# A change to a kernel

A Trainium2 kernel in raw Bass. Each change is traced through the code before it is run; then its result is given, and at the end why.

## The inputs

From the reference program:

~~~python
kernel_name = 'mk_cond_seq_d2_seqx_r4_830f2a'
~~~

The reference program's inputs, by name, type and shape:

~~~text
x: float32 [8, 512, 256]
cond_256: float32 [8, 64]
L0_cond_attn_gamma_w: float32 [256, 64]
L0_cond_attn_beta_w: float32 [256, 64]
L0_cond_W_q: float32 [256, 256]
L0_cond_W_k: float32 [256, 256]
L0_cond_W_v: float32 [256, 256]
L0_cond_W_o: float32 [256, 256]
L0_cond_attn_alpha_w: float32 [256, 64]
L0_cond_ffn_gamma_w: float32 [256, 64]
L0_cond_ffn_beta_w: float32 [256, 64]
L0_cond_gate_w: float32 [1024, 256]
L0_cond_hidden_w: float32 [1024, 256]
L0_cond_out_w: float32 [256, 1024]
L0_cond_out_b: float32 [256]
L0_cond_ffn_alpha_w: float32 [256, 64]
L1_cond_norm_w: float32 [256, 64]
L1_cond_up_w: float32 [2048, 256]
L1_cond_down_w: float32 [256, 1024]
~~~

## The kernel

This version passes the check below. Parts that the changes do not touch are left out, as marked.

~~~python
from contextlib import ExitStack
import concourse.bass as bass
from concourse import mybir
F32 = mybir.dt.float32
F32R = mybir.dt.float32r
F16 = mybir.dt.float16
BF16 = mybir.dt.bfloat16
ALU = mybir.AluOpType
ACT = mybir.ActivationFunctionType
AX_X = mybir.AxisListType.X
P = 128
EPS = 1e-6
QUANT_EPS = 1e-5
ROUND = 12582912.0
def build(nc, x, cond, w, out):
    B, S, D = x.shape
    C = cond.shape[1]
    F = w["gate_w"].shape[0]
# ... lines 19 to 21 left out
    KD = D // P
    KF = F // P
# ... lines 24 to 30 left out
    NCH = 2 * KF
# ... lines 32 to 34 left out
    T_XT1, T_H1, T_HH1, T_HL1 = 3, 4, 5, 5
# ... lines 36 to 41 left out
    T_OT = T_PV + STEPS + 2
    T_OP = (T_OT + 3, T_OT + 4)
    T_SQ2, T_XN2, T_XT2, T_H2, T_HH2, T_HL2 = [T_OT + n for n in (6, 7, 8, 9, 10, 10)]
    T_GH = [T_OT + 13 + n - (n > 5) for n in range(NCH)]
    T_DOWN = [t + 2 for t in T_GH]
# ... lines 47 to 52 left out
    assert T_DOWN[-1] + 1 < 3 * STEPS
# ... lines 54 to 57 left out
    NSC = 5
# ... lines 59 to 65 left out
    with ExitStack() as ctx:
# ... lines 67 to 80 left out
        wout = [sb(f"wout{i}", [P, KF, D], F32R) for i in range(2)]
        wdown = sb("wdown", [P, KF, D], BF16)
# ... lines 83 to 91 left out
        cur = sb("cur", [P, 2, NSC * KD])
# ... lines 93 to 97 left out
        xr = sb("xr", [P, TT, D])
        x1 = sb("x1", [P, TT, D])
        al = sb("al", [P, 3 * D])
        arow = al[0:B, :]
        obrow = xr[0:B, 0, :]
        xn = sb("xn", [P, TT, D])
        stat = sb("stat", [P, 2, 3, TT])
        h32 = sb("h32", [P, KD, S])
# ... lines 106 to 123 left out
        xt = [t[:, :, :].rearrange("p n t -> p (n t)") for t in (th, ug)]
        xn_flat = xn[:, :, :].rearrange("p t d -> p (t d)")
        rest = xt + [xn_flat[:, 0:S], xn_flat[:, S:2 * S]]
# ... lines 127 to 133 left out
        x1_flat = x1[:, :, :].rearrange("p t d -> p (t d)")
# ... lines 135 to 156 left out
        raw_gh = p32_flat[:, 0:2 * KF * D].rearrange("p (n i) -> p n i", i=D)
        raw_out = p32_flat[:, 2 * KF * D:2 * KF * D + KD * F].rearrange("p (n i) -> p n i", i=F)
        core = ps("core", [P, 4, 512])
        smb = [core[:, n, :] for n in range(2)]
        stb = [core[:, 2 + n, :] for n in range(2)]
        core_flat = core[:, :, :].rearrange("p a b -> p (a b)")
        pvb = ps("pvb", [P, 512])
        gen = [ps(f"gen{i}", [P, 512]) for i in range(3)]
        xt_bank = gen[1][:, 0:KD * P]
        down_bank = gen[1][:, D:2 * D]
        qt_bank = pvb[:, :].bitcast(BF16)
        XT_BANK, QK_BANK, V_BANK, OT_BANK, OP_BANK = (2, 0), (0, 1, 1, 2), (0, 2), (0, 1), (1, 2)
        Y_BANK = 2
        wbank = gen + [pvb]
        first_bank = [smb[0], pvb, smb[1], stb[0], stb[1], smb[0], pvb, smb[1], stb[0], pvb, gen[1], gen[0], gen[2]]
        up_bank = smb
        tern_bank = [smb[n].bitcast(BF16) for n in range(2)]
        def two_banks(b, pair):
            return (0, 2) if b == B - 1 else pair
        def gh_bank(b, n):
            return gen[0] if b == B - 1 else gen[n % 2]
        qkv_bank = [smb[1], stb[0], stb[1]]
        names = """past raw_gate_load raw_hidden_load raw_out_load raw_up0_load raw_up1_load raw_down_load raw_qk_load raw_v_load raw_o_load cond_load cond2_load ob_load ident_set consts_set cond_t cond_tc cw_t cw_tc cw2_t cw2_tc
        tab_mm tab_copy tab2_mm tab2_copy stack_first first_qh first_qm first_kh first_km first_kl qkv_t qkv_hi qkv_lo row_mm row_copy row_ob alpha_stored kones
        wt_t wt_hi wt_lo cur_set cur2_set
        xa_load xr_load al_load sq1 ms1 rs1 xn1 xt1 h32_1 hh1 hl1
# ... lines 183 to 189 stand in the diff
        sq3 ms3 rs3 xn3 xt3 h32_3 hh3 hl3 g_mm v2_mm gelu hmul amax qscale q32_ qi_ q_t q_tc d_mm final
        """.split()
        s = {n: sem(n) for n in names}
        def need(eng, name, per, b, k):
            v = b * per + k
            if isinstance(v, int) and (v <= 0 or b >= B):
                return
            eng.wait_ge(s[name], v)
        def ring(b, m):
            return (b * STEPS + m) % NP_BUF
        def past(eng, b):
            if not isinstance(b, int):
                eng.sem_inc(s["past"], 1)
        def run_pipeline(eng, iteration):
            for i in range(-1, B + 1):
                iteration(i, i >= 1, 0 <= i < B, i + 1 < B)
        def ahead(i, z, z_first, z_later):
            b = 0 if (i, z) == (-1, z_first) else i + 2 if z == z_later else B
            return [b] if b < B else []
        def timeline(i, prev, here, prep):
            there = (prep, here, prev)
            def at(z, t):
                return [i + 1 - t // STEPS] if t % STEPS == z and there[t // STEPS] else []
# ... lines 213 to 222 left out
            def at(lag):
                n = step - lag
                return [(n // TT, n % TT)] if 0 <= n < B * TT else []
# ... lines 226 to 236 left out
        def groups(raw, rows, kchunks, dst):
            tiles = [(r, k) for k in range(kchunks) for r in range(rows)]
            return [([raw(r, k) for r, k in tiles[4 * g:4 * g + 4]],
                     [t[:, :, :].rearrange("p k n -> p (k n)")[:, 512 * g:512 * g + 512] for t in dst])
                    for g in range(len(tiles) // 4)]
# ... lines 242 to 244 left out
        WG = (groups(cols(raw_o), KD, KD, wo)
              + groups(cols(raw_gh), 2 * KF, KD, wgh)
              + groups(cols(raw_out), KD, KF, wout))
        assert len(first_bank) == len(WG)
        WG_UP = groups(lambda r, k: raw_up[r // KF][:, r % KF, k * P:(k + 1) * P], 2 * KF, KD, wup)
# ... lines 250 to 265 left out
        def _(sp):
            def need_sp(name, per, b, k):
                need(sp, name, per, b, k)
                past(sp, b)
# ... lines 270 to 274 left out
            for i, n in enumerate(("gate", "hidden")):
                sp.dma_start(raw_gh[:, KF * i:KF * i + KF, :], w[f"{n}_w"].rearrange("(r p) i -> p r i", p=P)).then_inc(s[f"raw_{n}_load"], 16)
# ... lines 277 to 279 left out
            sp.dma_start(obrow[:, :], w["out_b"].rearrange("(o d) -> o d", o=1).broadcast_to([B, D])).then_inc(s["ob_load"], 16)
            def stack(b, tile):
                for n in range(2):
                    need_sp(f"parts{n}_st", 16 * KD, b, 16 * (tile + 1))
                pieces = ((0, GROUP, "stack_first"), (GROUP, HT, "stack0_ld")) if tile == 0 else ((0, HT, "stack1_ld"),)
                for h0, h1, name in pieces:
                    need_sp("st_mm", 2 * STEPS, b - 1, 4 * (tile * HT + h1))
# ... lines 287 to 310 left out
            def v_load(b, tile):
                need_sp("v_st", 16, b, 16)
                need_sp("pv_mm", NG * KT, b - 1, NG * KT // 2 * (tile + 1))
# ... lines 314 to 316 left out
            def shift(b, g):
                n0, n1 = g * GROUP * TT, (g + 1) * GROUP * TT
                need_sp("shift_c", 4 * NG, b, 4 * (g + 1))
                sp.dma_start(shift_d[bass.ds(b, 1), :, n0:n1, :].rearrange("o n m t -> m (o n) t"), shift3[:, :, :]).then_inc(s["shift_st"], 16)
                need_sp("shift_st", 16 * (H // GROUP), b, 16 * (g + 1))
                need_sp("st_mm", 2 * STEPS, b - 1, 4 * GROUP * (g + 1))
                sp.dma_start(qst[KROWS:KROWS + NPART, g * GROUP:(g + 1) * GROUP, :],
                             shift_d[bass.ds(b, 1), :, n0:n1, :].rearrange("o n (h j) t -> (o n) h (j t)", h=GROUP)).then_inc(s["shift_ld"], 16)
            def store_parts(b, j):
                need_sp("qk_l", 2 * KD, b, j + 1)
                sp.dma_start(parts_d[bass.ds(b, 1), j % 2, :, (j // 2) * P:(j // 2 + 1) * P, :].rearrange("o n p t -> p (o n) t"),
                             qk3[:, j % 2, :, :]).then_inc(s[f"parts{j % 2}_st"], 16)
            def load_xa(b):
                need_sp("sq1", TT, b, 0)
                need_sp("xn1", TT, b, 0)
                sp.dma_start(xa[:, :, :], rows_of(x, b)).then_inc(s["xa_load"], 16)
            def load_xr(b):
                need_sp("x1_", 2, b, 0)
                if b == 0:
                    sp.wait_ge(s["row_ob"], 1)
                sp.dma_start(xr[:, :, :], rows_of(x, b)).then_inc(s["xr_load"], 16)
            def store_x2(b):
                need_sp("x2_", 2, b, 2)
                sp.dma_start(rows_of(x2_d, b), x1[:, :, :]).then_inc(s["x2_st"], 16)
            def iteration(i, prev, here, prep):
                last, nxt = i - 1, i + 1
                if i == B - 1:
                    sp.wait_ge(s["v_mm"], TT // 2 * B)
                    sp.dma_start(raw_down.rearrange("p (r i) -> p r i", i=F), w["down_w"].rearrange("(r p) i -> p r i", p=P)).then_inc(s["raw_down_load"], 16)
                if not isinstance(i, int) or i >= 2:
                    store_x2(i - 2)
                if prev:
                    need_sp("yt", 2, last, 0)
                    need_sp("x1b", 1, last, 0)
                    if last == 0:
                        sp.wait_ge(s["alpha_stored"], 16)
                    sp.dma_start(al[:, :], alpha_d[bass.ds(last, 1), :].broadcast_to([P, 3 * D])).then_inc(s["al_load"], 16)
                if here:
                    v_load(i, 1)
                    shift(i, 1)
                    load_xr(i)
                if i + 2 < B:
                    load_xa(i + 2)
                if prep and i != -1:
                    store_parts(nxt, 0)
                    store_parts(nxt, 1)
                if i == -1:
                    first_stack()
                if here:
                    shift(i, 2)
                if prep:
                    if i != -1:
                        stack(nxt, 0)
                    store_parts(nxt, 2)
                    store_parts(nxt, 3)
                if here:
                    shift(i, 3)
                if prep:
                    need_sp("v_h", TT // 2, nxt, TT // 2)
# ... lines 376 to 400 left out
            def load_tile(b, t):
                if t == 0:
                    sp.wait_ge(s["x2_st"], 16 * (b + 1))
                need_sp("xn3", TT, b, t + 1 - TT)
# ... lines 405 to 407 left out
            def first_half(at):
# ... lines 409 to 411 left out
                for b, t in at(L_DOWN):
                    need_sp("final", TT, b, t + 1)
                    sp.dma_start(tile_of(out, b, t), x1_b[:, t, :]).then_inc(s[f"out_st{t}"], 16)
            def second_half(at):
                for b, t in at(0):
                    if b == 0 and t == 0:
                        sp.wait_ge(s["pv_mm"], NG * KT * B)
                    need_sp("final", TT, b, t + 1 - TT)
# ... lines 420 to 425 left out
        def _(pool):
# ... lines 427 to 435 left out
            pool.wait_ge(s["consts_set"], 3)
            def rstd(b, i):
                need(pool, f"sq{i}", TT, b, TT)
                past(pool, b)
                st = stat[:, i % 2]
                pool.tensor_scalar(st[:, 1, :], st[:, 0, :], 1.0 / D, EPS, ALU.mult, ALU.add).then_inc(s[f"ms{i}"], 1)
                need(pool, f"ms{i}", 1, b, 1)
                pool.tensor_tensor(st[:, 2, :], st[:, 1, :], half_pow[:, :], ALU.pow).then_inc(s[f"rs{i}"], 1)
            def h_lo(b, i, h):
                for k in range(1 if (b, i) == (0, 1) else KD):
                    need(pool, f"hh{i}", KD, b, k + 1)
                    pool.tensor_tensor(h[1][:, k, :], h32[:, k, :], h[0][:, k, :].bitcast(F32), ALU.subtract).then_inc(s[f"hl{i}"], 1)
            def qk_parts(b, j):
                need(pool, "qk_m", 2 * KD, b, j + 1)
                if b == 0 and j >= 2:
                    pool.wait_ge(s[f"parts{j % 2}_st"], 16)
                if (b, j) == (0, 2):
                    pool.wait_ge(s["first_kl"], 1)
                if (b, j) != (0, 1):
                    pool.tensor_tensor(qk3[:, j % 2, 2, :], rest[j], qk3[:, j % 2, 1, :], ALU.subtract).then_inc(s["qk_l"], 2 if (b, j) == (0, 2) else 1)
            def bias(b):
# ... lines 457 to 465 stand in the diff
                for t in range(TT):
                    pool.tensor_scalar(xn[:, t, :], xa[:, t, :], stat[:, 1, 2, t:t + 1], None, ALU.mult).then_inc(s["xn1"], 1)
            def a_low(b, n):
                need(pool, "ah", NCH, b, n + 1)
                need(pool, "y_mm", NCH, b, n - 1)
                pool.tensor_tensor(a2[1][:, n % 2, :], a32[:, n % 2, :], a2[0][:, n % 2, :].bitcast(F32), ALU.subtract).then_inc(s["a_lo"], 1)
            def iteration(i, *there):
                at, stream = timeline(i, *there)
                for z in range(STEPS):
                    for b in at(z, T_SQ2):
                        rstd(b, 2)
                    for n, t in enumerate(T_GH):
                        for b in at(z, t + 1):
                            if b != B - 1:
                                a_low(b, n)
                    for b in ahead(i, z, Z_SQ0, Z_SQ1[-1]):
                        rstd(b, 1)
                    for b in ahead(i, z, Z_XN0, Z_XN1):
                        if b > 0:
                            first_norm(b)
                    for b in at(z, T_HL1):
                        h_lo(b, 1, hp)
                    for b in at(z, T_HL2):
                        h_lo(b, 2, hs)
                    for j, t in enumerate(T_QK):
                        for b in at(z, t + 2):
                            qk_parts(b, j)
                    if isinstance(i, int) and i == -1 and z == T_V[1] + 3:
# ... lines 494 to 499 stand in the diff
                        for b in at(z, T_DOWN[KF * (c + 1) - 1] + 1):
                            second_residual(b, c)
                    for n, t in enumerate(T_GH):
                        for b in at(z, t):
                            if b == B - 1:
                                a_low(b, n)
                    run_between(i, z, first_half, second_half)
            def rstd_b(b, t):
                need(pool, "sq3", TT, b, t + 1)
                past(pool, b)
                pool.tensor_scalar(stat[:, 1, 1, t:t + 1], stat[:, 1, 0, t:t + 1], 1.0 / D, EPS, ALU.mult, ALU.add).then_inc(s["ms3"], 1)
                need(pool, "ms3", TT, b, t + 1)
                pool.tensor_tensor(stat[:, 1, 2, t:t + 1], stat[:, 1, 1, t:t + 1], half_pow[:, 0:1], ALU.pow).then_inc(s["rs3"], 1)
            def h_lo_b(b, t):
                need(pool, "hh3", TT, b, t + 1)
                a = slice(t * P, (t + 1) * P)
                pool.tensor_tensor(hp[1][:, :, a], h32_b[:, :, a], hp[0][:, :, a].bitcast(F32), ALU.subtract).then_inc(s["hl3"], 1)
            def integers(b, t):
                if b == 0 and t == 0:
                    pool.wait_ge(s["up_t"], len(WG_UP))
                need(pool, "q32_", TT, b, t + 1)
                need(pool, "q_t", TT, b, t - 1)
                past(pool, b)
                pool.tensor_scalar(qi[t % 2], q32[t % 2], -ROUND, 1.0, ALU.add, ALU.mult).then_inc(s["qi_"], 1)
# ... lines 524 to 528 left out
            def second_half(at):
                for b, t in at(L_Q):
                    integers(b, t)
            run_pipeline(pool, iteration)
            run_after(first_half, second_half)
        @block.scalar
        def _(act):
            def split_hi(gs, t_sem, hi_sem, banks, g0=0, g1=None):
                for g in range(g0, len(gs) if g1 is None else g1):
                    act.wait_ge(s[t_sem], g + 1)
                    act.copy(gs[g][1][0], banks[g % len(banks)][:, :]).then_inc(s[hi_sem], 1)
            act.dma_start(xa[:, :, :], rows_of(x, 0)).then_inc(s["xa_load"], 16)
            for i, n in enumerate(("W_q", "W_k", "W_v")):
                act.dma_start(raw_qkv[:, KD * i:KD * i + KD, :], w[n].rearrange("(r p) i -> p r i", p=P)).then_inc(s["raw_v_load" if n == "W_v" else "raw_qk_load"], 16)
            def other_tables():
                act.wait_ge(s["cw2_t"], 1)
                act.copy(x1_flat[0:C, 0:(NSC - NFIRST) * D], core_flat[0:C, 2 * S:2 * S + (NSC - NFIRST) * D]).then_inc(s["cw2_tc"], 1)
                act.copy(cwT_rows, pvb[0:C, :]).then_inc(s["cw2_tc"], 1)
            def squares(b, i, src, t0=0, t1=TT):
                for t in range(t0, t1):
                    act.activation(xn[:, t, :], src[:, t, :], ACT.Square, accum_out=stat[:, i % 2, 0, t:t + 1]).then_inc(s[f"sq{i}"], 1)
            def xnorm_rest(b):
# ... lines 551 to 556 stand in the diff
                    act.copy(h[0][:, k, :], h32[:, k, :]).then_inc(s[f"hh{i}"], 1)
            def exp(b, m):
                for k in range(2):
                    need(act, "st_mm", 2 * STEPS, b, 2 * m + k + 1)
                    if k == 0:
                        need(act, "pv_mm", NG * KT, b, (m - NP_BUF) // 2 + 1)
                    act.activation(p32[:, ring(b, m), k * S:(k + 1) * S], stb[k], ACT.Exp, scale=SCALE).then_inc(s["exp_"], 1)
            def o_out(b, g):
                need(act, "pv_mm", NG * KT, b, KT * (g + 1))
                need(act, "o_tr", NG, b, g)
                act.copy(oraw[:, :], pvb[:, :]).then_inc(s["o_raw"], 1)
            def tanh(b, n):
                need(act, "gh_mm", NCH, b, n + 1)
                if n == 0:
                    need(act, "qk_l", 2 * KD, b + 2, 2)
                need(act, "u_", NCH, b, n - 1)
                act.activation(th[:, n % 2, :], gh_bank(b, n)[:, 0:HALF], ACT.Tanh, scale=0.5).then_inc(s["tanh_"], 1)
            def a_high(b, n):
                need(act, "a_", NCH, b, n + 1)
                need(act, "y_mm", NCH, b, n - 1)
                act.copy(a2[0][:, n % 2, :], a32[:, n % 2, :]).then_inc(s["ah"], 1)
            def qk_high(b, j):
# ... lines 579 to 583 left out
                act.copy(qk3[:, j % 2, 0, :], gen[QK_BANK[j]][:, :]).then_inc(s["qk_h"], 1)
            def v_high(b, j):
                need(act, "v_mm", TT // 2, b, j + 1)
                need(act, "v_st", 16, b, 0)
                act.copy(v3[:, 2 * j:2 * j + 2, :, 0:DH], gen[V_BANK[j]][:, :].rearrange("p (t h d) -> p t h d", t=2, h=H)).then_inc(s["v_h"], 1)
            def qk_middle(b, j):
# ... lines 590 to 593 left out
                act.copy(qk3[:, j % 2, 1, :], rest[j]).then_inc(s["qk_m"], 1)
# ... lines 595 to 600 left out
            def o_high(b):
                need(act, "gh_mm", NCH, b, 0)
                for k in range(KD):
                    need(act, "o_t", KD, b, k + 1)
                    act.copy(hs[0][:, k, :], gen[two_banks(b, OT_BANK)[k]][:, :]).then_inc(s["oh"], 1)
            def iteration(i, *there):
                at, stream = timeline(i, *there)
                for z in range(STEPS):
                    for b, m in stream(z, T_PV + 1):
                        if m % (2 * KT) == 2 * KT - 1:
                            o_out(b, m // (2 * KT))
                    for b in at(z, T_XN2 + 1):
                        xnorm_rest(b)
                    for j, t in enumerate(T_QK):
                        for b in at(z, t + 1):
                            qk_high(b, j)
                    for j, t in enumerate(T_V):
                        for b in at(z, t + 1):
                            v_high(b, j)
                    for n, t in enumerate(T_GH):
                        for b in at(z, t + 1):
                            if b != B - 1:
                                tanh(b, n)
                    for b, m in stream(z, T_ST):
                        exp(b, m)
                    for j, t in enumerate(T_QK):
                        for b in at(z, t + 2):
# ... lines 628 to 633 stand in the diff
                        need(act, "v_mm", TT // 2, b, 0)
                        h_hi(b, 1, hp)
                        if b == 0:
                            split_hi(WG_QKV, "qkv_t", "qkv_hi", qkv_bank, 1, 3)
                    if i == -1 and z in W_HI:
                        split_hi(WG, "wt_t", "wt_hi", first_bank, *W_HI[z])
                    if i == -1 and z == T_QK[1] + 2:
                        act.wait_ge(s["first_kh"], 16)
                        first_rows(act, kst, 1, K_PARTS, 0)
                        act.wait_ge(s["first_km"], 16)
                        first_rows(act, kst, 1, K_PARTS, 1)
                    if i == -1 and z == Z_REST + 1:
                        other_tables()
                    for b in at(z, T_SQ2):
                        need(act, "x1_", 2, b, 2)
                        need(act, "xt1", KD, b + 2, KD)
                        squares(b, 2, x1)
                    for b in at(z, T_HH2):
                        h_hi(b, 2, hs)
                    for n, t in enumerate(T_GH):
                        for b in at(z, t + 1):
                            if b != B - 1:
                                a_high(b, n)
                    for t in range(TT):
                        for b in ahead(i, z, Z_SQ0, Z_SQ1[t]):
                            need(act, "xa_load", 16, b, 16)
                            need(act, "qk_l", 2 * KD, b, 0)
                            need(act, "xt2", KD, b - 3, KD)
# ... lines 662 to 671 left out
            def split_up(n):
                act.wait_ge(s["up_t"], n + 1)
                act.copy(WG_UP[UP_ORDER[n]][1][0], up_bank[n % 2]).then_inc(s["up_hi"], 1)
            def first_half(at):
                for b, t in at(L_HH3):
# ... lines 677 to 681 left out
                    act.copy(hp[0][:, :, a], h32_b[:, :, a]).then_inc(s["hh3"], 1)
# ... lines 683 to 703 left out
        def _(dve):
            dve.wait_ge(s["cond_t"], 1)
            dve.tensor_copy(condT[:, :], gen[0][0:C, 0:B]).then_inc(s["cond_tc"], 1)
# ... lines 707 to 709 left out
            def first_tables():
                dve.wait_ge(s["tab_mm"], 1)
                dve.tensor_copy(table[:, 0:nf, :].rearrange("p n b -> p (n b)"), gen[1][:, 0:nf * B]).then_inc(s["tab_copy"], 1)
                dve.wait_ge(s["tab_copy"], 1)
                dve.tensor_copy(cur[:, 0, 0:nf].unsqueeze(2), table[:, 0:nf, bass.ds(0, 1)]).then_inc(s["cur_set"], 1)
            def other_tables():
                dve.wait_ge(s["tab2_mm"], 1)
                dve.tensor_copy(table[:, nf:nt - KD, :].rearrange("p n b -> p (n b)"), gen[1][:, 0:(nt - KD - nf) * B]).then_inc(s["tab2_copy"], 1)
                dve.tensor_scalar(table[:, nt - KD:nt, :].rearrange("p n b -> p (n b)"), gen[1][:, (nt - KD - nf) * B:(nt - nf) * B], 1.0, None, ALU.add).then_inc(s["tab2_copy"], 1)
                dve.wait_ge(s["row_mm"], 1)
                dve.tensor_copy(arow[:, 0:2 * D], gen[0][0:B, :]).then_inc(s["row_copy"], 1)
                dve.wait_ge(s["row_copy"], 1)
                dve.wait_ge(s["ob_load"], 16)
                dve.tensor_tensor(arow[:, 2 * D:3 * D], arow[:, D:2 * D], obrow[:, :], ALU.mult).then_inc(s["row_ob"], 1)
# ... lines 724 to 728 left out
            def xnorm(b, i, src, n):
                need(dve, f"rs{i}", 1, b, 1)
                for t in range(n):
                    dve.tensor_scalar(xn[:, t, :], src[:, t, :], stat[:, i % 2, 2, t:t + 1], None, ALU.mult).then_inc(s[f"xn{i}"], 1)
            def affine(b, i, gamma, beta, c):
                for k in range(KD):
                    need(dve, f"xt{i}", KD, b, k + 1)
                    scale = cur[:, c, gamma * KD + k:gamma * KD + k + 1]
                    if beta is None:
                        dve.tensor_scalar(h32[:, k, :], gen[XT_BANK[k]][:, :], scale, None, ALU.mult).then_inc(s[f"h32_{i}"], 1)
                    else:
                        dve.tensor_scalar(h32[:, k, :], gen[XT_BANK[k]][:, :], scale, cur[:, c, beta * KD + k:beta * KD + k + 1],
                                          ALU.mult, ALU.add).then_inc(s[f"h32_{i}"], 1)
            def tiles(t):
                return t.rearrange("p (t d) -> p t d", t=2)
            def scaled(name, to, src, col):
                dve.tensor_tensor(tiles(to), tiles(src[:, :]),
                                  al[:, col:col + D].unsqueeze(1).broadcast_to([P, 2, D]), ALU.mult).then_inc(s[name], 1)
            def maxima(b, n):
                need(dve, "smax_mm", 2 * STEPS, b, n + 1)
                dve.tensor_reduce(negmax[:, n // TT, n % TT:n % TT + 1], smb[n % 2], AX_X, ALU.max, negate=True).then_inc(s["smax"], 1)
            def shift_parts(b, g):
                turned = smb[0][0:GROUP * TT, 0:P]
                need(dve, "shift_t", NG, b, g + 1)
                need(dve, "shift_st", 16 * NG, b, 16 * g)
                dve.tensor_copy(shift3[:, 0, :], turned).then_inc(s["shift_c"], 1)
                need(dve, "shift_c", 4 * NG, b, 4 * g + 1)
                dve.tensor_tensor(shift32[:, :], turned, shift3[:, 0, :], ALU.subtract).then_inc(s["shift_c"], 1)
                need(dve, "shift_c", 4 * NG, b, 4 * g + 2)
                dve.tensor_copy(shift3[:, 1, :], shift32[:, :]).then_inc(s["shift_c"], 1)
                need(dve, "shift_c", 4 * NG, b, 4 * g + 3)
                dve.tensor_tensor(shift3[:, 2, :], shift32[:, :], shift3[:, 1, :], ALU.subtract).then_inc(s["shift_c"], 1)
            def heads_out(b, g):
                need(dve, "o_tr", NG, b, g + 1)
                need(dve, "o_norm", NG, b, g)
                pv = pvb[:, :].rearrange("p (q h w) -> p q h w", q=TT, w=VW)
                dve.reciprocal(orec[:, :, :].unsqueeze(3), pv[:, :, :, DH:DH + 1]).then_inc(s["o_rec"], 1)
                need(dve, "o_rec", NG, b, g + 1)
                if g == 0:
                    need(dve, "o_t", KD, b, 0)
                dve.tensor_tensor(o[:, :, g * GROUP * DH:(g + 1) * GROUP * DH].rearrange("p q (h d) -> p q h d", d=DH), pv[:, :, :, 0:DH],
# ... lines 770 to 775 stand in the diff
                    dve.tensor_tensor(qk3[:, 1, 2, :], rest[1], qk3[:, 1, 1, :], ALU.subtract).then_inc(s["first_kl"], 1)
            def o_low(b):
                for k in range(KD):
                    need(dve, "oh", KD, b, k + 1)
                    dve.tensor_tensor(hs[1][:, k, :], gen[two_banks(b, OT_BANK)[k]][:, :], hs[0][:, k, :].bitcast(F32), ALU.subtract).then_inc(s["ol"], 1)
# ... lines 781 to 793 stand in the diff
                                         in1=gh_bank(b, n)[:, 0:HALF], op0=ALU.add, op1=ALU.mult).then_inc(s["u_"], 1)
                need(dve, "u_", NCH, b, n + 1)
                need(dve, "a_lo", NCH, b, n - 1)
                dve.scalar_tensor_tensor(out=a32[:, n % 2, :], in0=ug[:, n % 2, :], scalar=0.5,
                                         in1=gh_bank(b, n)[:, HALF:2 * HALF], op0=ALU.mult, op1=ALU.mult).then_inc(s["a_"], 1)
            def second_scaling(b, c):
                need(dve, "y_mm", NCH, b, KF * (c + 1))
                scaled("yt", h32[:, c, :], gen[Y_BANK], D)
            def ternary_weights(step):
                if step == 0:
                    dve.wait_ge(s["raw_down_load"], 16)
                    dve.tensor_reduce(wabs[:, :], raw_down, AX_X, ALU.add, apply_absolute_value=True).then_inc(s["wsum"], 1)
                if step == 2:
                    dve.wait_ge(s["wsum_mm"], 1)
                    dve.tensor_scalar(wmean[:, :], smb[1][:, 0:1], 1.0 / (D * F), QUANT_EPS, ALU.mult, ALU.max).then_inc(s["wq_"], 1)
                    dve.wait_ge(s["wq_"], 1)
                    dve.reciprocal(winv[:, :], wmean[:, :]).then_inc(s["wq_"], 1)
                    dve.wait_ge(s["wq_"], 2)
                    dve.tensor_scalar(raw_down, raw_down, winv[:, 0:1], 1.0, ALU.mult, ALU.min).then_inc(s["wq_"], 1)
                if step == 3:
                    dve.wait_ge(s["wq_"], 3)
                    dve.tensor_scalar(raw_down, raw_down, -1.0, ROUND, ALU.max, ALU.add).then_inc(s["wq_"], 1)
                if step == 4:
                    dve.wait_ge(s["wq_"], 4)
                    dve.wait_ge(s["xt2"], KD * (B - 1))
                    dve.wait_ge(s["qk_l"], 2 * KD * B)
                    dve.tensor_scalar(tern, raw_down, ROUND, None, ALU.subtract).then_inc(s["tern"], 1)
                if step >= 5:
                    n = step - 5
                    dve.wait_ge(s["tern_t_"], n + 1)
                    dve.tensor_copy(wdown[:, n * KF // 2:(n + 1) * KF // 2, :].rearrange("p k n -> p (k n)"), tern_bank[n]).then_inc(s["tern_c"], 1)
            def split_up(n):
                hi, lo = WG_UP[UP_ORDER[n]][1]
                dve.wait_ge(s["up_hi"], n + 1)
                dve.tensor_tensor(lo, up_bank[n % 2], hi.bitcast(F32), ALU.subtract).then_inc(s["up_lo"], 1)
            def iteration(i, *there):
                at, stream = timeline(i, *there)
                for z in range(STEPS):
                    for b in at(z, T_DOWN[KF - 1] + 1):
                        second_scaling(b, 0)
                    for b, m in stream(z, T_PV + 2):
                        if m % (2 * KT) == 2 * KT - 1:
                            heads_out(b, m // (2 * KT))
                    for g, t in enumerate(T_TURN):
                        for b in at(z, t):
                            shift_parts(b, g)
                    for b, m in stream(z, T_MAX):
                        maxima(b, 2 * m)
                    for n, t in enumerate(T_GH):
                        for b in at(z, t + 1):
                            if b != B - 1:
                                swiglu(b, n)
                    for b, m in stream(z, T_MAX):
# ... lines 847 to 854 stand in the diff
                            split_lo(WG_QKV, "qkv_hi", "qkv_lo", qkv_bank, 0, 1)
                            first_tables()
                        else:
                            if b == 1:
# ... lines 859 to 867 stand in the diff
                            split_lo(WG_QKV, "qkv_hi", "qkv_lo", qkv_bank, 1, 3)
                    for c in range(2):
                        for b in at(z, T_OP[c] + 1):
                            first_residual(b, c)
                    for b in at(z, T_H2):
                        need(dve, "cur2_set", 1, b, 1)
                        need(dve, "hl1", KD, b + 2, KD)
                        affine(b, 2, 2, 3, 1)
                    for b in at(z, T_OT + 1):
                        o_low(b)
                    for j, t in enumerate(T_QK):
                        for b in at(z, t + 1):
                            qk_rest(b, j)
                    for b in at(z, T_XN2):
                        xnorm(b, 2, x1, TT // 2)
                        dve.tensor_copy(cur[:, 1, :].unsqueeze(2), table[:, :, bass.ds(b, 1)]).then_inc(s["cur2_set"], 1)
                    if i == -1 and z in W_LO:
                        split_lo(WG, "wt_hi", "wt_lo", first_bank, *W_LO[z])
                    if i == B - 1 and z in Z_TERN:
                        ternary_weights(Z_TERN.index(z))
                    for n, t in enumerate(T_GH):
# ... lines 889 to 895 left out
            def norm_b(b, t):
                if t == 0:
                    need(dve, "h32_3", KD * TT, b, 0)
                    dve.tensor_copy(cur[:, 0, :].unsqueeze(2), table[:, :, bass.ds(b, 1)]).then_inc(s["cur_set"], 1)
                need(dve, "rs3", TT, b, t + 1)
                dve.tensor_scalar(xn_b[:, t, :], xa[:, t, :], stat[:, 1, 2, t:t + 1], None, ALU.mult).then_inc(s["xn3"], 1)
            def scale_b(b, t):
# ... lines 903 to 906 left out
                if t == 0:
                    need(dve, "cur_set", 1, b, B + 1)
                for k in range(KD):
                    dve.tensor_scalar(h32_b[:, k, t * P:(t + 1) * P], xt_bank[:, k * P:(k + 1) * P], cur[:, 0, 4 * KD + k:4 * KD + k + 1],
                                      None, ALU.mult).then_inc(s["h32_3"], 1)
            def h_mul(b, t, c):
                need(dve, "gelu", 2 * TT, b, 2 * t + c + 1)
                need(dve, "v2_mm", 2 * TT, b, 2 * t + c + 1)
                dve.tensor_tensor(hb[t % 2][:, c * S:(c + 1) * S], stb[c], ge[:, c, :], ALU.mult).then_inc(s["hmul"], 1)
            def quantise(b, t):
# ... lines 917 to 920 left out
                dve.tensor_scalar(q[1], q[0], QUANT_EPS, 1.0 / 127.0, ALU.max, ALU.mult).then_inc(s["qscale"], 1)
                need(dve, "qscale", 3 * TT, b, 3 * t + 1)
                dve.reciprocal(q[2], q[1]).then_inc(s["qscale"], 1)
                dve.tensor_scalar(q[3], q[1], wmean[:, 0:1], None, ALU.mult).then_inc(s["qscale"], 1)
                need(dve, "qscale", 3 * TT, b, 3 * t + 3)
                need(dve, "qi_", TT, b, t - 1)
                dve.tensor_scalar(q32[t % 2], hb[t % 2], q[2], ROUND, ALU.mult, ALU.add).then_inc(s["q32_"], 1)
# ... lines 928 to 931 left out
            def finish(b, t):
# ... lines 933 to 935 left out
                dve.scalar_tensor_tensor(out=x1_b[:, t, :], in0=down_bank, scalar=qs[:, t, 3:4],
                                         in1=xr_b[:, t, :], op0=ALU.mult, op1=ALU.add).then_inc(s["final"], 1)
# ... lines 938 to 956 left out
        def _(pe):
# ... lines 958 to 964 left out
            pe.transpose(gen[0][0:C, 0:B], condr[:, :], ident[0:B, 0:B]).then_inc(s["cond_t"], 1)
# ... lines 966 to 980 left out
            for i in range(NFIRST):
                for k in range(KD):
                    n = i * KD + k
                    last = pe.matmul(gen[1][:, n * B:(n + 1) * B], cwT_first[:, i, k * P:(k + 1) * P], condT[:, :], start=True, stop=True)
            last.then_inc(s["tab_mm"], 1)
            def other_tables(step):
# ... lines 987 to 996 left out
                else:
                    pe.wait_ge(s["cw2_tc"], 2)
                    for i in range(NSC - NFIRST):
                        for k in range(KD):
                            n = i * KD + k
                            last = pe.matmul(gen[1][:, n * B:(n + 1) * B], cwT_rest[:, i, k * P:(k + 1) * P], condT[:, :], start=True, stop=True)
                    last.then_inc(s["tab2_mm"], 1)
                    pe.matmul(gen[0][0:B, :], condT[:, :], cwT_rows, start=True, stop=True).then_inc(s["row_mm"], 1)
# ... lines 1005 to 1024 left out
            def norm_t(b, i):
                need(pe, f"xn{i}", TT, b, TT)
                for k in range(KD):
                    for t in range(TT):
                        last = pe.transpose(gen[XT_BANK[k]][:, t * P:(t + 1) * P], xn[:, t, k * P:(k + 1) * P], ident[:, :])
                    last.then_inc(s[f"xt{i}"], 1)
# ... lines 1031 to 1065 left out
                need(pe, "o_raw", NG, b, g + 1)
                for q in range(TT):
                    last = pe.transpose(pvb[:, q * P:(q + 1) * P], oraw[:, q * P:(q + 1) * P], ident[:, :])
                last.then_inc(s["o_tr"], 1)
            def project_qk(b, j):
                if j == 0:
                    need(pe, "hl1", KD, b, KD)
                if b == 0 and j < 2:
                    pe.wait_ge(s["qkv_lo"], 2 + j)
                for name, per, other, k in ((), (("xt_", 2, b - 2, 1),), (("qk_r", 2 * KD, b, 2),), (("h32_2", KD, b - 2, 1), ("xt_", 2, b - 2, 2)))[j]:
                    need(pe, name, per, other, k)
                col0 = ((j % 2) * KD + j // 2) * P
                exact(gen[QK_BANK[j]][:, :], [(col(wqkv, k, col0, P), col(hp, k, 0, S)) for k in range(KD)]).then_inc(s["qk_mm"], 1)
            def project_v(b, j):
                if j == 0:
                    need(pe, "h32_2", KD, b - 2, 2)
                need(pe, "qk_r", 2 * KD, b, (1, 2 * KD)[j])
                for t in range(2):
                    last = exact(gen[V_BANK[j]][:, t * D:(t + 1) * D],
                                 [(col(hp, k, (2 * j + t) * P, P), col(wqkv, k, 2 * D, D)) for k in range(KD)])
                last.then_inc(s["v_mm"], 1)
            def turn_o(b):
                need(pe, "o_norm", NG, b, NG)
                need(pe, "a_", NCH, b, 0)
                need(pe, "v_h", TT // 2, b + 1, TT // 2)
                for k in range(KD):
                    for t in range(TT):
                        last = pe.transpose(gen[two_banks(b, OT_BANK)[k]][:, t * P:(t + 1) * P], o[:, t, k * P:(k + 1) * P], ident[:, :])
                    last.then_inc(s["o_t"], 1)
            def project_o(b, c):
                if c == 0:
                    need(pe, "ol", KD, b, KD)
                if c == 1:
                    need(pe, "yt", 2, b, 0)
                    need(pe, "h32_1", KD, b + 2, 1)
                for t in range(2):
                    last = exact(gen[two_banks(b, OP_BANK)[c]][:, t * D:(t + 1) * D],
                                 [(col(oT, k, (2 * c + t) * P, P), col(wo, k, 0, D)) for k in range(KD)])
                last.then_inc(s["oproj"], 1)
            def gate_hidden(b, n):
                c, j = n // KF, n % KF
                if n == 0:
                    need(pe, "hl2", KD, b, KD)
                    need(pe, "v_h", TT // 2, b + 2, 1)
                need(pe, "a_", NCH, b, n if b == B - 1 else n - 1)
                for k2 in range(2):
                    last = exact(gh_bank(b, n)[:, k2 * HALF:(k2 + 1) * HALF],
                                 [(col(wgh, k, k2 * F + j * P, P), col(hs, k, c * HALF, HALF)) for k in range(KD)])
                last.then_inc(s["gh_mm"], 1)
            def swiglu_down(b, n):
                c, j = n // KF, n % KF
                if n == 0:
                    need(pe, "v_h", TT // 2, b + 2, 2)
                if n == KF:
                    need(pe, "yt", 2, b, 1)
                need(pe, "ah", NCH, b, n + 1)
                need(pe, "a_lo", NCH, b, n + 1)
                for t in range(2):
                    last = exact(gen[Y_BANK][:, t * D:(t + 1) * D],
                                 [([p[:, n % 2, t * P:(t + 1) * P] for p in a2], [p[:, j, :] for p in wout])],
                                 start=(j == 0 and t == 0), stop=(j == KF - 1), skip_group_check=True)
                last.then_inc(s["y_mm"], 1)
            def ternary_weights(step):
# ... lines 1129 to 1132 left out
                if step >= 5:
# ... lines 1134 to 1136 left out
                    for j in range(KF // 2):
                        for r in range(KD):
                            a = r * F + (n * KF // 2 + j) * P
# ... lines 1140 to 1156 left out
            def iteration(i, *there):
                at, stream = timeline(i, *there)
                for z in range(STEPS):
# ... lines 1160 to 1183 left out
                    for b in at(z, T_XT1):
                        need(pe, "v_h", TT // 2, b, 0)
                        need(pe, "yt", 2, b - 3, 2)
                        need(pe, "ol", KD, b - 2, 1)
# ... lines 1188 to 1191 left out
                    for c in range(2):
                        for b in at(z, T_OP[c]):
# ... lines 1194 to 1210 left out
                    for n, t in enumerate(T_DOWN):
# ... lines 1212 to 1238 left out
            def q_transpose(b, t):
# ... lines 1240 to 1243 left out
                for j in range(KF):
                    last = pe.transpose(qt_bank[:, j * P:(j + 1) * P], qi[t % 2][:, j * P:(j + 1) * P], ident_bf[:, :])
                last.then_inc(s["q_t"], 1)
            def down(b, t):
# ... lines 1248 to 1250 left out
                for j in range(KF):
                    last = pe.matmul(down_bank, qT[t % 2][:, j * P:(j + 1) * P], wdown[:, j, :], start=(j == 0), stop=(j == KF - 1))
# ... lines 1253 to 1286 left out
~~~

## The check

Each version is built for the chip and then run in the instruction-level simulator with its race detector on. The run must end, and the outputs must be finite and agree with the reference within bounds. A version can fail by a data race, a semaphore race, a deadlock, NaN or inf, wrong values, a read of memory that it has not written, or a refusal by the build. The simulator fills memory that was never written with NaN and refuses most reads of bytes that still belong to an earlier tile.

## Change 1, to the kernel above

~~~diff
--- before.py
+++ after.py
@@ -183,7 +183,7 @@
         qk_mm qk_h qk_r qk_m qk_l v_mm v_h parts0_st parts1_st v_st stack0_ld stack1_ld v0_ld v1_ld
         smax_mm smax shift_t shift_c shift_st shift_ld
         st_mm exp_ pv_mm o_raw o_tr o_rec o_norm
-        o_t oh ol oproj xt_ x1_ x1b sq2 ms2 rs2 xn2 xt2 h32_2 hh2 hl2
+        o_t oh ol oproj xt_ x1_ x1b ym sq2 ms2 rs2 xn2 xt2 h32_2 hh2 hl2
         gh_mm tanh_ u_ a_ ah a_lo y_mm yt x2_ x2_st
         wsum wsum_mm wq_ tern tern_t_ tern_c up_t up_hi up_lo
         x2_ld0 x2_ld1 x2_ld2 x2_ld3 xr_ld0 xr_ld1 xr_ld2 xr_ld3 out_st0 out_st1 out_st2 out_st3
@@ -457,9 +457,19 @@
                 need(pool, "xn2", TT, b, TT)
                 need(pool, "al_load", 16, b, 16)
                 pool.tensor_tensor(x1[:, :, :], x1[:, :, :], al[:, 2 * D:3 * D].unsqueeze(1).broadcast_to([P, TT, D]), ALU.add).then_inc(s["x1b"], 1)
+            def first_residual(b, c):
+                if c == 0:
+                    need(pool, "xr_load", 16, b, 16)
+                    need(pool, "x2_st", 16, b, 0)
+                need(pool, "xt_", 2, b, c + 1)
+                pool.tensor_tensor(x1[:, 2 * c:2 * c + 2, :], xt[c].rearrange("p (t d) -> p t d", t=2), xr[:, 2 * c:2 * c + 2, :], ALU.add).then_inc(s["x1_"], 1)
             def second_residual(b, c):
                 need(pool, "x1b", 1, b, 1)
                 need(pool, "yt", 2, b, c + 1)
+                if c == 1:
+                    y = h32[:, 1, :].rearrange("p (t d) -> p t d", t=2)
+                    pool.tensor_tensor(y, y, al[:, D:2 * D].unsqueeze(1).broadcast_to([P, 2, D]), ALU.mult).then_inc(s["ym"], 1)
+                    need(pool, "ym", 1, b, 1)
                 pool.tensor_tensor(x1[:, 2 * c:2 * c + 2, :], h32[:, c, :].rearrange("p (t d) -> p t d", t=2), x1[:, 2 * c:2 * c + 2, :], ALU.add).then_inc(s["x2_"], 1)
             def first_norm(b):
                 need(pool, "rs1", 1, b, 1)
@@ -494,6 +504,9 @@
                         pool.wait_ge(s["qk_l"], 2 * KD)
                         pool.memset(kst[KROWS:KROWS + NPART, :, :], 1.0).then_inc(s["kones"], 1)
                         pool.wait_ge(s["kones"], 1)
+                    for c in range(2):
+                        for b in at(z, T_OP[c] + 1):
+                            first_residual(b, c)
                     for b in at(z, T_BIAS):
                         bias(b)
                     for c in range(2):
@@ -551,6 +564,17 @@
                 need(act, "rs2", 1, b, 1)
                 for t in range(TT // 2, TT):
                     act.activation(xn[:, t, :], x1[:, t, :], ACT.Copy, scale=stat[:, 0, 2, t:t + 1]).then_inc(s["xn2"], 1)
+            def affine(b):
+                need(act, "cur_set", 1, b, 1)
+                need(act, "x2_", 2, b - 3, 2)
+                for k in range(KD):
+                    need(act, "xt1", KD, b, k + 1)
+                    act.activation(h32[:, k, :], gen[XT_BANK[k]][:, :], ACT.Identity, bias=cur[:, 0, KD + k:KD + k + 1],
+                                   scale=cur[:, 0, k:k + 1]).then_inc(s["h32_1"], 1)
+            def y_out(b):
+                need(act, "y_mm", NCH, b, NCH)
+                need(act, "h32_2", KD, b, KD)
+                act.copy(h32[:, 1, :], gen[Y_BANK][:, :]).then_inc(s["yt"], 1)
             def h_hi(b, i, h):
                 for k in range(KD):
                     need(act, f"h32_{i}", KD, b, k + 1)
@@ -628,6 +652,11 @@
                             qk_middle(b, j)
                     for b in at(z, T_OT + 1):
                         o_high(b)
+                    for b in at(z, T_DOWN[2 * KF - 1] + 1):
+                        y_out(b)
+                    for b in at(z, T_H1):
+                        if b > 0:
+                            affine(b)
                     if i == -1 and z == Z_XN0:
                         split_hi(WG_QKV, "qkv_t", "qkv_hi", qkv_bank, 0, 1)
                     for b in at(z, T_HH1):
@@ -770,6 +799,8 @@
                                   orec[:, :, :].unsqueeze(3).broadcast_to([P, TT, GROUP, DH]), ALU.mult).then_inc(s["o_norm"], 1)
             def qk_rest(b, j):
                 need(dve, "qk_h", 2 * KD, b, j + 1)
+                if j < 2:
+                    need(dve, "x1_", 2, b - 2, j + 1)
                 dve.tensor_tensor(rest[j], gen[QK_BANK[j]][:, :], qk3[:, j % 2, 0, :], ALU.subtract).then_inc(s["qk_r"], 1)
                 if (b, j) == (0, 1):
                     dve.wait_ge(s["qk_m"], 2)
@@ -781,13 +812,9 @@
             def first_residual(b, c):
                 if c == 0:
                     need(dve, "al_load", 16, b, 16)
-                    need(dve, "xr_load", 16, b, 16)
-                    need(dve, "x2_st", 16, b, 0)
                     need(dve, "qk_l", 2 * KD, b + 1, 2 * KD)
                 need(dve, "oproj", 2, b, c + 1)
                 scaled("xt_", xt[c], gen[two_banks(b, OP_BANK)[c]], 0)
-                need(dve, "xt_", 2, b, c + 1)
-                dve.tensor_tensor(x1[:, 2 * c:2 * c + 2, :], tiles(xt[c]), xr[:, 2 * c:2 * c + 2, :], ALU.add).then_inc(s["x1_"], 1)
             def swiglu(b, n):
                 need(dve, "tanh_", NCH, b, n + 1)
                 dve.scalar_tensor_tensor(out=ug[:, n % 2, :], in0=th[:, n % 2, :], scalar=1.0,
@@ -847,8 +874,6 @@
                         maxima(b, 2 * m + 1)
                     if i == -1 and z == Z_REST + 4:
                         other_tables()
-                    for b in at(z, T_DOWN[2 * KF - 1] + 1):
-                        second_scaling(b, 1)
                     for b in ahead(i, z, Z_XN0, Z_XN1):
                         if b == 0:
                             xnorm(b, 1, xa, TT)
@@ -859,9 +884,9 @@
                                 dve.wait_ge(s["tab2_copy"], 2)
                             dve.tensor_copy(cur[:, 0, :].unsqueeze(2), table[:, :, bass.ds(b, 1)]).then_inc(s["cur_set"], 1)
                     for b in at(z, T_H1):
-                        need(dve, "cur_set", 1, b, 1)
-                        need(dve, "x2_", 2, b - 3, 2)
-                        affine(b, 1, 0, 1, 0)
+                        if b == 0:
+                            need(dve, "cur_set", 1, b, 1)
+                            affine(b, 1, 0, 1, 0)
                         if i == -1:
                             dve.wait_ge(s["hh1"], KD)
                             dve.tensor_tensor(hp[1][:, 1, :], h32[:, 1, :], hp[0][:, 1, :].bitcast(F32), ALU.subtract).then_inc(s["hl1"], 1)
~~~

### Trace

Step 1, the hunks in order.
- Names: adds semaphore `ym`.
- Pool: adds `first_residual` (reads xt[c], which is th or ug, and xr; writes x1; waits xr_load, x2_st, xt_; increments x1_). `second_residual` c=1 gains an in-place multiply of h32[:,1,:] by al[:, D:2D] under ym.
- Pool loop: calls `first_residual` at T_OP[c]+1, before bias.
- Scalar: adds `affine` (gen[2], gen[0] to h32, cur slot 0, h32_1) and `y_out` (gen[2] to h32[:,1,:], yt).
- Scalar loop: places both, affine only for b>0.
- Vector `qk_rest`: j<2 waits x1_ of b-2.
- Vector `first_residual`: loses the add and the xr_load and x2_st waits.
- Vector loop: loses `second_scaling(b, 1)`; keeps affine only for b=0.

Step 2, ym and operand legality. KD=2, D=256 and S=512 fit `h32[:, 1, :].rearrange("p (t d) -> p t d", t=2)` with al broadcast to [P,2,256]. All Pool operands are SBUF, as the Trainium skill requires ("PSUM": GpSimd cannot touch PSUM). The in-place multiply increments ym, and `need(pool, "ym", 1, b, 1)` holds the add back: b=0 waits 1, b=2 waits 3. The Scalar reads of gen banks are legal, and scale and bias are [P,1] columns. Scale `cur[:, 0, k]` and bias `cur[:, 0, KD + k]` equal the old gamma=0, beta=1 columns.

Step 3, al. The old yt second increment came after al[:, D:2D] had been read. Now yt comes from a plain copy, and Pool reads al later. Can the next al load overwrite it? SP waits `need_sp("yt", 2, last, 0)` and `need_sp("x1b", 1, last, 0)`, neither of which covers the multiply. But in the same iteration, just before, `store_x2(i - 2)` waits x2_ of batch i-2 = last-1. With i=2: last=1, and x2_ >= 2 means batch 0's add, hence its multiply, is finished. For last=0 there is no reader of an earlier batch. The suspicion ends at store_x2's wait. Pool's own read follows `need(pool, "al_load", 16, b, 16)` in bias.

Step 4, yt from two engines. For batch b, Vector makes 2b+1 and Scalar 2b+2. Scalar waits y_mm = NCH(b+1); PE at n=KF waits yt 2b+1 first, so Scalar cannot come early. Vector's first increment of b+1 needs y_mm of b+1, whose chain passes PE project_o c=1 waiting yt 2(b+1). The two incrementers are ordered. Bank gen[2] is released by the same counts, now after Scalar's read.

Step 5, h32_1 from two engines. Batch 0 gives 1, 2 from Vector. Scalar's h_hi(0) waits both, then affine(1) gives 3, 4. PE's `need(pe, "h32_1", KD, b + 2, 1)` before project_o c=1 protects gen[2]; project_qk's hl1 wait, through hh1 and h32_1, protects gen[0].

affine(b) on Scalar: for b=1, the last prior readers are batch 0's hl1 subtractions; xt1 of batch 1 comes from PE after project_qk(0,0) waited hl1 = KD. For b=3 the wait is x2_ >= 2. For y_out, hl2 reads of h32 are finished, since gate_hidden n=0 waits hl2 and y_mm follows. Vector's affine(b,2) waits hl1 of b+2, hence Scalar's writes. For b=B-2 that wait vanishes; does Pool's read of batch B-3's h32 still precede it? Vector lost its x2_st wait, but xt2 follows xn2, rs2, sq2 and x1_, and Pool's first_residual waits x2_st of the previous batch. That orders it.

Step 7, cur slot 0. Vector writes cur for b+1 at Z_XN1 of iteration b-1 without a wait on Scalar's affine(b). Is affine(b) finished? Vector's qk_rest(b, j) waits qk_h, which follows qk_mm, hl1, hh1 and h32_1 of b. Z_XN1's value is not printed, but Pool's order bounds it: rstd(b+1,1) at Z_SQ1[-1] needs sq1, which waits qk_l of b, all issued by Pool at T_QK+2; first_norm at Z_XN1 needs rs1. So Z_XN1 lies beyond T_QK[3]+2, and Vector has already passed qk_rest(b,3). The read is finished before the copy.

Step 8, xt (th, ug). Pool now reads after Vector moves on.
- qk_rest(b,0) and (b,1) rewrite them: the new wait x1_ >= 2(b-2)+j+1 covers this; b=2 waits 1 and 2, b=1 skips.
- tanh(b,0) writes th: gh_mm follows hl2, xn2, sq2 and `need(act, "x1_", 2, b, 2)`; swiglu follows tanh.
- first_residual(b+1) rewrites xt: it waits qk_l of b+2, whose qk_rest waited x1_ of b. For the last batch, o_high waits gh_mm of the previous batch, which already implies its x1_.

Step 9, x1 and xr. load_xr waits x1_ 2b, now incremented by the reader itself. Pool's write to x1 waits x2_st 16b. squares waits x1_ before reading; bias stays on Pool and waits xn2.

Step 10, deadlock. Pool at T_OP[1]+1 = T_OT+5 waits xt_, produced by Vector at the same step after oproj; project_o c=1 needs Scalar's h32_1 of b+2, whose xn1 Pool issued an iteration earlier. Vector's qk_rest(b,1) at T_QK[1]+1 waits Pool's x1_ of b-2. T_QK is unseen, but if qk_rest preceded first_residual(b-2) in Vector order, the first_residual write, guarded only by qk_l of b-1, would race in the passing code; so it comes later, and Pool's qk_parts(b,j) comes one step after that. Scalar's affine waits xt1 (PE step 3), whose ol(b-2) was already needed before Vector's affine at the same step; o_high stands ahead of affine. y_out waits PE's step before it, fed by earlier ah. affine's x2_ of b-3 was issued an iteration earlier, by `T_DOWN[-1] + 1 < 3 * STEPS`. No cycle appears.

Step 11, the later phase. x2_st gates its loads from x2_d.

Step 12, forecast. No fault was found. The riskiest new access is Pool's late read of al, closed by store_x2's x2_ wait ahead of the al load; next is Scalar's read of cur, closed by qk_rest's qk_h wait. Residual doubt lies in unprinted step constants. The expectation is a pass.

Verdict before the run: it passes the check (chance of passing: 85 in 100).

### Result

The version failed with a data race.

~~~text
PsumBankConflict: PSUM bank conflict (core 0): PE WRITE(gen2) and the earlier Activation READ(gen2) both use PSUM bank 7, partitions 0-31, and nothing orders them: the earlier instruction is Activation instruction #1026 and engine PE is only synchronized with Activation instructions through #1025.
Prior Instruction I-4688 : ACT TensorCopy wait:S[h32_2]>=14 out=[dt.float32@h32_set+512:[[1024, 128], [1, 512]]] in=[dt.float32@gen2_set:[[512, 128], [1, 512]]]  update:S[yt]++1
Current Instruction I-15037 :  PE Matmult out=[dt.float32@gen2_set:[[512, 128], [1, 128]]] in=[dt.float32@ident_set:[[128, 128], [1, 128]], dt.float32@o_set+128:[[1024, 128], [1, 128]]] start_tensor_calc=True stop_tensor_calc=True is_transpose=True tile_size=(128, 128) tile_position=(0, 0) 
~~~

## Trying a fix

The message sets a PE transpose into `gen2` against an earlier Scalar copy out of it. The copy is `y_out`: its wait `h32_2` >= 14 is KD * (b + 1), so b = 6. The transpose reads `o` at offset 128, so it is `turn_o` with k = 1; only b == B - 1 sends that to `gen[2]`, through `two_banks`. `turn_o` waits `o_norm` and `a_`. Formerly Vector's `second_scaling(b, 1)` read the bank before that engine's later `o_norm`; the change moved the read to Scalar with `y_out`, and PE's `yt` wait stands only in `project_o`, after `turn_o`. Step 4 missed this writer. The last `turn_o` has to wait for all `yt` of the previous batch, 2 * b. Other batches turn into gen[0] and gen[1]. The other printed writers of `gen[2]` need no further wait.

~~~diff
--- before.py
+++ after.py
@@ -1113,4 +1113,6 @@
                 need(pe, "o_norm", NG, b, NG)
                 need(pe, "a_", NCH, b, 0)
+                if b == B - 1:
+                    need(pe, "yt", 2, b, 0)
                 need(pe, "v_h", TT // 2, b + 1, TT // 2)
                 for k in range(KD):
~~~

The wait counts the increment that `y_out` makes on completing its read, so the transpose follows it. The next `yt` increment needs `y_mm` of the last batch, which PE issues after this wait, so no semaphore race is added. The previous batch's last `swiglu_down` should stand earlier on PE, as `T_DOWN` against `T_OT` suggests, so no deadlock is expected. Doubt remains over left-out lines and a later fault in the tail or second phase. Chance of passing: 84 in 100.

The patched version passed the check.

The run passed, which fits the cause; the patched version was not run on a chip. The wait cures the fault. It also holds back the last batch's k = 0 transposes into gen[0], which did not need it. One wording is false: "PE's `yt` wait stands only in `project_o`"; `swiglu_down` at n == KF and the loop at `T_XT1` also wait yt. The forecast against deadlock rested on the unprinted value of `STEPS` and on the left-out line that calls `turn_o`.

## Why change 1 failed

The rule is in the Trainium skill's "PSUM" page: a TensorE write and a ScalarE read overlapping in one bank and quadrant raise `PSUM_COLLISION` and can return wrong data. Before the change, o_norm covered the bank without naming it, because the reader stood ahead of the last batch's last `heads_out` on Vector's queue. The value of `STEPS` is not printed, so that order is inferred from the pass of the version before the change. On a chip the result could be wrong if the two overlap; that was not run.

The trace in hindsight. Step 4 went wrong: "Bank gen[2] is released by the same counts, now after Scalar's read." It looked only at waits on yt, such as the one before `project_o` c=1, and did not list every PE writer of gen[2]. `turn_o` was never traced.

The printed `two_banks` and the three waits in `turn_o` were enough to find it. Step 1 noted that `second_scaling(b, 1)` left Vector, but asked nothing about what its place there had protected.

Step 5 names only `project_o` c=1 for gen[2], but it speaks of `affine`'s read, and the patched version leaves that order as it is. Step 6 says Vector's hl1 wait vanishes for B-2; it vanishes for B-1 too, where the same x2_st order covers the write. Step 3 holds: `store_x2` already waits x2_ >= 2·last before the al load.

To carry over. When a PSUM read moves to another engine, list every access by another engine to that bank and quadrant, special-case batches included, and check that each is ordered against the read in its new place, by its own wait, by an earlier wait on its engine or by a chain of waits. A wait on the old engine's later work may have covered the read only by queue order.
